# A change to a kernel

A Trainium2 kernel in raw Bass. Each change is traced through the code before it is run; then its result is given, and at the end why.

## The inputs

From the reference program:

~~~python
kernel_name = 'mk_seq_preln_d1_jaxref_r8_dd3721'
_drawn_inputs = setup_inputs
def setup_inputs(seed: int=0):
    np.random.seed(seed)
    _w = jnp.asarray
    def _L0_attn_setup():
        import jax, jax.numpy as jnp
        import numpy as np
        B, L, D_IN, D_OUT, H, WIN = (1, 256, 128, 128, 16, 64)
        D_H = D_OUT // H
        key = jax.random.key(seed)
        ks = jax.random.split(key, 5)
        s = 0.02
        return {'x': jax.random.normal(ks[0], (B, L, D_IN), dtype=jnp.float32), 'Wq': jax.random.normal(ks[1], (D_IN, D_OUT), dtype=jnp.float32) * s, 'Wk': jax.random.normal(ks[2], (D_IN, D_OUT), dtype=jnp.float32) * s, 'Wv': jax.random.normal(ks[3], (D_IN, D_OUT), dtype=jnp.float32) * s, 'Wo': jax.random.normal(ks[4], (D_OUT, D_IN), dtype=jnp.float32) * s}
    _L0_attn_in = _L0_attn_setup()
    def _L0_ffn_setup():
        import jax, jax.numpy as jnp
        import numpy as np
        TOP_K = 2
        CAPACITY_FACTOR = 1.0
        key = jax.random.key(seed)
        ks = jax.random.split(key, 4)
        sl, bs, hs, ffn, E = (256, 8, 128, 512, 8)
        x = jax.random.normal(ks[0], (sl, bs, hs), dtype=jnp.float32)
        w_router = jax.random.normal(ks[1], (hs, E), dtype=jnp.float32) * 0.02
        w1 = jax.random.normal(ks[2], (E, hs, ffn), dtype=jnp.float32) * 0.02
        w2 = jax.random.normal(ks[3], (E, ffn, hs), dtype=jnp.float32) * 0.02
        bias = jnp.zeros((1, 1, hs), dtype=jnp.float32)
        return {'x': x, 'w_router': w_router, 'w1': w1, 'w2': w2, 'bias': bias}
    _L0_ffn_in = _L0_ffn_setup()
    _d = {'L0_attn_x': _L0_attn_in['x'], 'L0_attn_Wq': _L0_attn_in['Wq'], 'L0_attn_Wk': _L0_attn_in['Wk'], 'L0_attn_Wv': _L0_attn_in['Wv'], 'L0_attn_Wo': _L0_attn_in['Wo'], 'L0_ffn_w_router': _L0_ffn_in['w_router'], 'L0_ffn_w1': _L0_ffn_in['w1'], 'L0_ffn_w2': _L0_ffn_in['w2'], 'L0_ffn_bias': _L0_ffn_in['bias']}
    _x0 = _d['L0_attn_x']
    _d['L0_attn_x'] = jax.random.normal(jax.random.fold_in(jax.random.key(seed), 1), (8, 1024, 128), dtype=_x0.dtype)
    del _x0
    return _d
def setup_inputs(seed=0):
    import zlib
    import numpy as np
    out = dict(_drawn_inputs(seed))
    spreads = {'L0_ffn_bias': (0.0, 0.1)}
    factors = {'L0_attn_Wq': 8.0,
     'L0_attn_Wk': 8.0,
     'L0_attn_Wv': 8.0,
     'L0_attn_Wo': 7.971,
     'L0_ffn_w_router': 5.303,
     'L0_ffn_w1': 4.756,
     'L0_ffn_w2': 4.689}
    for name, (base, spread) in spreads.items():
        noise = np.random.default_rng([zlib.crc32(name.encode()), seed]).standard_normal(out[name].shape)
        drawn = base * np.exp(spread * noise) if base else spread * noise
        out[name] = jnp.asarray(drawn.astype(out[name].dtype))
    for name, factor in factors.items():
        out[name] = (out[name] * factor).astype(out[name].dtype)
    return out
~~~

## The kernel

This version passes the check below. Parts that the changes do not touch are left out, as marked.

~~~python
import concourse.bass as bass
from concourse import mybir
from contextlib import ExitStack
F32 = mybir.dt.float32
F32R = mybir.dt.float32r
BF16 = mybir.dt.bfloat16
I32 = mybir.dt.int32
U32 = mybir.dt.uint32
ALU = mybir.AluOpType
ACT = mybir.ActivationFunctionType
AX = mybir.AxisListType
BATCH, SEQ, D = 8, 1024, 128
H, DH, WIN = 16, 8, 64
E, TOPK, F = 8, 2, 512
T = BATCH * SEQ
CAP = TOPK * T // E
P = 128
NTILE = T // P
NPAIR = NTILE // 2
PAIRS_PER_SEQ = SEQ // (2 * P)
GROUP = SEQ // P
NGROUP = NTILE // GROUP
BLK = WIN
UNITS = 8
HP = H // 2
QUADS = 4
HQ = H // QUADS
VW = 2 * DH + 2
ROW = D + E + 1
SPP = CAP // P
LEAD = 3
FRONT = 4
NEG = -1.0e30
EPS = 1e-5
MAGIC = float(0x5F3759DF)
LOWEST = -104.0
FC = F // P
ROUTED_AT = PAIRS_PER_SEQ - 2
START = 2
CHUNKS = SPP // 4
ADDED = 16 * 4 * CHUNKS // 2
def moe_block_kernel(nc, x, wq, wk, wv, wo, w_router, w1, w2, bias, out):
    ctx = ExitStack()
    with ctx:
        def sb(name, shape, dt=F32):
            return ctx.enter_context(nc.sbuf_tensor(name, shape, dt))
        def sem(name):
            return ctx.enter_context(nc.semaphore(name))
        slots_dram = nc.dram_tensor("slots_dram", (E * CAP, ROW), F32, kind="Internal").ap()
        rows_sb = sb("rows_sb", [P, FRONT + NTILE, ROW])
        logits_sb = sb("logits_sb", [P, FRONT + NTILE, E])
        wq_sb = sb("wq_sb", [P, D])
        wk_sb = sb("wk_sb", [P, D])
        wv_sb = sb("wv_sb", [P, D])
        wo_sb = sb("wo_sb", [HP * DH, 2, D])
        wr_sb = sb("wr_sb", [P, E])
        bias_sb = sb("bias_sb", [P, D])
# ... lines 58 to 70 stand in the diff
        veps = sb("veps", [P, 4])
        rs_i = sb("rs_i", [P, 4], I32)
        rs_a = sb("rs_a", [P, 4])
        rs_y = sb("rs_y", [P, 4])
        xn = sb("xn", [P, 2, D])
        xn2 = sb("xn2", [P, 2, D])
# ... lines 77 to 85 stand in the diff
        rden = sb("rden", [P, 2, 2 * HP])
        ctx_sb = sb("ctx_sb", [P, 2, 3 * HP, DH])
        ctxT = sb("ctxT", [HP * DH, 2, 2, 2, BLK])
        xbias = sb("xbias", [P, 2, 2, D])
        r_m = sb("r_m", [P, GROUP])
        r_sh = sb("r_sh", [P, GROUP, E])
        r_ex = sb("r_ex", [P, GROUP, E])
        r_t = sb("r_t", [P, GROUP, E])
        r_oh = sb("r_oh", [P, 2, GROUP, E])
        r_sel = sb("r_sel", [P, GROUP + 1, E], BF16)
        r_pos = sb("r_pos", [P, GROUP, E])
        r_cnt = sb("r_cnt", [P, E])
        send_rows = sb("send_rows", [P, GROUP, ROW])
# ... lines 99 to 104 stand in the diff
        y_sb = sb("y_sb", [P, 2, 4, D])
        with nc.sbuf_tensor("x_sb", [P, FRONT + NTILE + 2 * 3, D], F32) as x_sb:
            pass
        hT = sb("hT", [P, 2, FC, 4 * P])
        bank = [ctx.enter_context(nc.psum_tensor(f"bank{i}", [P, 512], F32)) for i in range(8)]
        scores = bank[0:4]
        pt_ps = bank[4]
        o_ps = bank[5:7]
        misc = bank[7]
        last_rows = rows_sb[:, FRONT + NTILE - GROUP:, :]
        last_normed = rows_sb[:, FRONT + NTILE - 2:, 0:D]
        COUNTS = 256
        CTX_T, ATT = 0, 256
        def ctx_view(s):
            return o_ps[s][:, 0:2 * HP * VW].rearrange("p (j c) -> p j c", c=VW)
# ... lines 120 to 125 stand in the diff
        s_xn = sem("s_xn")
        s_xn2 = sem("s_xn2")
        s_xnT = sem("s_xnT")
        s_xnT_sb = sem("s_xnT_sb")
        s_qk = sem("s_qk")
        s_q_sb = sem("s_q_sb")
        s_k01_sb = sem("s_k01_sb")
        s_k23_sb = sem("s_k23_sb")
        s_v = sem("s_v")
        s_v_sb = sem("s_v_sb")
        s_qbd = sem("s_qbd")
# ... lines 137 to 161 left out
        s_turn_pool = sem("s_turn_pool")
        s_turn_dve = sem("s_turn_dve")
        s_scat = sem("s_scat")
# ... lines 165 to 173 left out
        f_gelu = sem("f_gelu")
        f_y = sem("f_y")
        f_y_sb = sem("f_y_sb")
        f_add = [sem(f"f_add{i}") for i in range(2)]
        f_added = sem("f_added")
        block = ctx.enter_context(nc.Block())
        def walk(engine, pair):
            with engine.Fori(1, PAIRS_PER_SEQ) as n:
                pair(n)
            with engine.Fori(1, BATCH) as b:
                with engine.Fori(0, ROUTED_AT) as i:
# ... lines 185 to 190 stand in the diff
            sp.dma_start(x_sb[:, FRONT:FRONT + 16, :], xr[:, 0:16, :]).then_inc(ld_x[0], 16)
            for src, dst in ((wq, wq_sb), (wk, wk_sb), (wv, wv_sb), (w_router, wr_sb)):
                sp.dma_start(dst[:, :], src).then_inc(ld_w, 16)
            wo4 = wo.rearrange("(j two d) n -> two j d n", two=2, d=DH)
            for two in range(2):
                for j in range(HP):
                    sp.dma_start(wo_sb[j * DH:(j + 1) * DH, two, :], wo4[two, j]).then_inc(ld_w, 16)
            sp.dma_start(bias_sb[:, :], bias.rearrange("a b d -> (a b) d").to_broadcast([P, D])).then_inc(ld_w, 16)
            sp.dma_start(x_sb[:, FRONT + 16:FRONT + NTILE, :], xr[:, 16:NTILE, :]).then_inc(ld_x[1], 16)
            sp.wait_ge(c_pool, 20)
            for e in range(E):
                sp.dma_start(slots_dram[e * CAP:(e + 1) * CAP, :].rearrange("(p j) w -> p (j w)", p=P),
                             empty_rows[:, :, :].rearrange("p j w -> p (j w)")).then_inc(d_init, 16)
            sp.dma_start(out[T:T + CAP, :].rearrange("(p j) w -> p j w", p=P),
                         empty_rows[:, :, 0:D]).then_inc(d_init, 16)
            out_tiles = out[0:T, :].rearrange("(t p) d -> p t d", p=P)
            def keep_rows(n):
                sp.wait_ge(s_xn2, n + 1)
                sp.dma_start(rows_sb[:, bass.ds(2 * n, 2), 0:D], xn2[:, :, :]).then_inc(s_rows, 16)
            def stage(g, n):
                sp.wait_ge(s_rows, START + 16 * (n + 1))
                sp.sem_inc(s_turn_sp, 1)
                sp.wait_ge(s_slot, g + 1)
                sp.dma_start(send_rows[:, :, :],
                             rows_sb[:, bass.ds(FRONT + g * GROUP, GROUP), :]).then_inc(s_send, 16)
            def put_out(n):
                sp.wait_ge(s_xbias, n + 1)
                sp.dma_start(out_tiles[:, bass.ds(2 * n, 2), :],
                             xbias[:, bass.ds(n % 2, 1)].rearrange("p o s d -> p (o s) d")).then_inc(s_out, 16)
# ... lines 220 to 231 left out
            def load_weights(e, r):
                sp.dma_start(w1_sb[:, r:r + 1, :], w1_e[:, bass.ds(e, 1), :]).then_inc(ld_e[r], 16)
                sp.dma_start(w2_sb[:, r:r + 1, :, :], w2_e[:, bass.ds(e, 1)]).then_inc(ld_e[r], 16)
            def load_slots(e, r):
                for c in range(CHUNKS):
                    sp.dma_start(xg[:, r:r + 1, 4 * c:4 * c + 4, :].rearrange("p o j w -> p o (j w)"),
                                 slots_e[:, bass.ds(e, 1), 4 * c * ROW:4 * (c + 1) * ROW]).then_inc(ld_g[r][c], 16)
# ... lines 239 to 244 left out
            load_slots(1, 1)
            with sp.Fori(1, E // 2) as ee:
                for r in range(2):
                    sp.wait_ge(f_y, CHUNKS * (2 * ee - 1 + r))
                    sp.sem_inc(s_turn_sp, 1)
                    load_weights(2 * ee + r, r)
                    for i in range(2):
                        sp.wait_ge(f_add[i], ADDED * (2 * ee - 1 + r))
                        sp.sem_inc(s_turn_sp, 1)
                    load_slots(2 * ee + r, r)
        @block.gpsimd
# ... lines 256 to 303 stand in the diff
                        pool.indirect_dma_start(
                            out=slots_dram,
                            out_offset=bass.IndirectOffsetOnAxis(ap=slot_id[:, k, j:j + 1].bitcast(U32), axis=0),
                            in_=rows[:, j, :],
                            in_offset=None, bounds_check=E * CAP - 1, oob_is_err=False).then_inc(s_scat, 16)
            def pair(n, g=None):
                pool.wait_ge(s_q_sb, n + 2)
                pool.wait_ge(s_scores, UNITS * n + 4)
                spread_queries(n + 1, 0)
                if g is not None:
                    pool.wait_ge(s_send, 16 * g + 16)
                    pool.sem_inc(s_turn_pool, 1)
# ... lines 316 to 318 left out
            def leave(n):
                pool.wait_ge(s_x2, START + 2 * n + 2)
                pool.wait_ge(s_out, START + 16 * n)
                pool.tensor_tensor(out=xbias[:, bass.ds(n % 2, 1)].rearrange("p o s d -> p (o s) d"),
                                   in0=x_sb[:, bass.ds(2 * n + FRONT, 2), :],
                                   in1=bias_sb[:, :].unsqueeze(1).to_broadcast([P, 2, D]),
                                   op=ALU.add).then_inc(s_xbias, 1)
            pool.wait_ge(c_dve, 2)
            pool.wait_ge(s_q_sb, 1)
# ... lines 328 to 332 left out
            with pool.Fori(1, PAIRS_PER_SEQ) as n:
# ... lines 334 to 336 left out
            with pool.Fori(1, BATCH) as b:
                for i in range(PAIRS_PER_SEQ):
                    n = b * PAIRS_PER_SEQ + i
# ... lines 340 to 343 left out
                pool.sem_inc(s_sent, 1)
# ... lines 345 to 348 left out
            def add_results(ee, r):
                for c in range(CHUNKS):
                    pool.wait_ge(f_y_sb, 2 + (2 * ee + r) * CHUNKS + c + 1)
                    pool.sem_inc(s_turn_pool, 1)
                    pool.wait_ge(d_init, 16 * (E + 1))
                    for k in range(4):
                        pool.indirect_dma_start(
                            out=out,
                            out_offset=bass.IndirectOffsetOnAxis(
                                ap=xg[:, r, 4 * c + k, ROW - 1:ROW].bitcast(U32), axis=0),
                            in_=y_sb[:, c % 2, k, :],
                            in_offset=None, bounds_check=T + CAP - 1, oob_is_err=True,
                            compute_op=ALU.add).then_inc(f_add[c % 2], 16)
                pool.wait_ge(f_add[0], ADDED * (2 * ee + r + 1))
                pool.sem_inc(s_turn_pool, 1)
                pool.wait_ge(f_add[1], ADDED * (2 * ee + r + 1))
                pool.sem_inc(f_added, 1)
            pool.wait_ge(s_out, START + 16 * NPAIR)
            with pool.Fori(0, E // 2) as ee:
                for r in range(2):
# ... lines 369 to 390 stand in the diff
                def put(half, ring, windows, t):
                    v = v_sb[half, bass.ds(ring, 1), windows, :, 0:2 * DH].rearrange("p o w j c -> p (o w) j c")
                    tile = misc[half, t * P:(t + 1) * P].rearrange("p (j c) -> p j c", j=HP).unsqueeze(1)
                    return nc.scalar.activation(v, tile.to_broadcast([BLK, windows.stop - windows.start, HP, 2 * DH]),
                                                ACT.Copy)
                put(low, m % 2, slice(0, 2), 0)
                put(low, m % 2, slice(2, 4), 1)
                put(high, m % 2, slice(1, 3), 0)
                put(high, m % 2, slice(3, 4), 1)
                put(high, (m + 1) % 2, slice(0, 1), 1).then_inc(s_v_sb, 1)
            def exps(n, k):
                act.wait_ge(s_max, UNITS * n + k + 1)
                for c in range(4):
                    last = nc.scalar.activation(probs[:, k % 4, c, :], scores[k % 4][:, c * P:(c + 1) * P], ACT.Exp,
                                                bias=negmax[:, k % 4, c:c + 1])
                last.then_inc(s_exp, 1)
            def context_T(n, s):
                act.wait_ge(s_ctxT, 2 * n + s + 1)
                nc.scalar.activation(ctxT[:, s, :, :, :],
                                     o_ps[s][0:HP * DH, CTX_T:CTX_T + 2 * P].rearrange(
                                         "p (b h q) -> p h b q", b=2, h=2), ACT.Copy).then_inc(s_ctxT_sb, 1)
            def router_T(n):
                act.wait_ge(s_xn2T, START + n + 1)
                nc.scalar.activation(xn2T[:, :], misc[:, 0:2 * P], ACT.Copy).then_inc(s_xn2T_sb, 1)
            def gate_exps(g):
                act.wait_ge(s_shift, g + 1)
                nc.scalar.activation(r_ex[:, :, :], r_sh[:, :, :], ACT.Exp).then_inc(s_rexp, 1)
            def pair(n, g=None, first=False):
                for k in range(UNITS):
                    if k + LEAD < UNITS:
                        exps(n, k + LEAD)
                    else:
                        exps(n + 1, k + LEAD - UNITS)
# ... lines 424 to 430 stand in the diff
                        gate_exps(g)
                    if k == 5:
                        router_T(n)
                    if k == 6:
                        context_T(n, 0)
            act.wait_ge(c_dve, 2)
            query_key(0)
            values(0)
            for k in range(LEAD):
                exps(0, k)
# ... lines 441 to 446 left out
            def slots_hi(q, c):
                act.wait_ge(f_xT, q + 1)
                nc.scalar.activation(xT_hl[:, c % 2, 0, :], pt_ps[:, :], ACT.Copy).then_inc(f_xT_hi, 1)
# ... lines 450 to 462 left out
        def _(dve):
            class Chain:
                def __init__(self, base):
                    self.base, self.steps = base, 0
# ... lines 467 to 469 left out
                def wait(self):
                    dve.wait_ge(dve_chain, self.base + self.steps)
            def norms(chain, first, second, steps, normed=xn2):
                tiles = [x_sb[:, bass.ds(2 * a + FRONT + s, 1), :].rearrange("p o d -> p (o d)")
# ... lines 474 to 477 left out
                for step in steps:
                    if step > 0:
                        chain.wait()
                    if step == 0:
                        for i, t in enumerate(tiles):
                            last = nc.vector.bn_stats(stats[:, i, :], t)
                        chain.mark(last)
                    elif step == 1:
                        nc.vector.tensor_tensor(out=mean, in0=stats[:, 0:w, 1], in1=stats[:, 0:w, 4], op=ALU.add)
                        nc.vector.tensor_tensor(out=v, in0=stats[:, 0:w, 2], in1=stats[:, 0:w, 5], op=ALU.add)
                        chain.mark(nc.vector.tensor_tensor(out=diff, in0=stats[:, 0:w, 1], in1=stats[:, 0:w, 4],
                                                           op=ALU.subtract))
                    elif step == 2:
                        nc.vector.tensor_scalar(mean, mean, 0.5, None, ALU.mult)
                        nc.vector.tensor_scalar(v, v, 1.0 / D, EPS, ALU.mult, ALU.add)
                        chain.mark(nc.vector.scalar_tensor_tensor(out=diff, in0=diff, scalar=0.25, in1=diff,
                                                                  op0=ALU.mult, op1=ALU.mult))
                    elif step == 3:
                        chain.mark(nc.vector.tensor_tensor(out=v, in0=v, in1=diff, op=ALU.add))
# ... lines 497 to 499 left out
                    elif step == 5:
                        chain.mark(nc.vector.tensor_scalar(y.bitcast(I32), rs_i[:, 0:w], -1.0, MAGIC, ALU.mult, ALU.add))
                    elif step < 15 and step % 3 == 0:
                        chain.mark(nc.vector.scalar_tensor_tensor(out=a, in0=y, scalar=-0.5, in1=y,
                                                                  op0=ALU.mult, op1=ALU.mult))
                    elif step < 15 and step % 3 == 1:
                        chain.mark(nc.vector.tensor_tensor(out=a, in0=a, in1=v, op=ALU.mult))
                    elif step < 15:
                        chain.mark(nc.vector.scalar_tensor_tensor(out=y, in0=a, scalar=1.5, in1=y,
                                                                  op0=ALU.add, op1=ALU.mult))
                    else:
                        i = 0
                        for which, dst, done in ((first, xn, s_xn), (second, normed, s_xn2)):
                            if which is None:
                                continue
                            for s in range(2):
                                last = nc.vector.tensor_scalar(dst[:, s, :], tiles[i], meanvar[:, i, 0:1],
                                                               rs_y[:, i:i + 1], ALU.subtract, ALU.mult)
                                i += 1
                            last.then_inc(done, 1)
            ALL = range(16)
            def prep_T(m):
                dve.wait_ge(s_xnT, m + 1)
# ... lines 523 to 534 stand in the diff
                                        AX.X, ALU.max, negate=True).then_inc(s_max, 1)
            def probs_T(n, k):
                dve.wait_ge(s_pt, UNITS * n + k + 1)
                nc.vector.tensor_copy(probsT[:, k % 2, :, :].rearrange("p c j -> p (c j)"),
                                      pt_ps[:, :]).then_inc(s_pt_sb, 1)
            def normalise(chain, n, s):
                dve.wait_ge(s_pv, UNITS * n + 4 * s + 4)
                o = ctx_view(s)
                chain.mark(nc.vector.reciprocal(rden[:, s, :], o[:, :, 2 * DH]))
                chain.wait()
                for par in range(2):
                    q = slice(par * BLK, (par + 1) * BLK)
                    last = nc.vector.tensor_tensor(out=ctx_sb[q, s, 0:2 * HP, :], in0=o[q, :, par * DH:(par + 1) * DH],
                                                   in1=rden[q, s, :].unsqueeze(2).to_broadcast([BLK, 2 * HP, DH]),
                                                   op=ALU.mult)
                last.then_inc(s_ctx, 1)
            def residual(n, s):
                dve.wait_ge(s_att, 2 * n + s + 1)
                t = x_sb[:, bass.ds(2 * n + FRONT + s, 1), :].rearrange("p o d -> p (o d)")
                nc.vector.tensor_tensor(out=t, in0=o_ps[s][:, ATT:ATT + D], in1=t, op=ALU.add).then_inc(s_x2, 1)
            def logits(n):
                dve.wait_ge(s_lg, n + 1)
                nc.vector.tensor_copy(logits_sb[:, bass.ds(2 * n, 2), :].rearrange("p t e -> p (t e)"),
                                      misc[:, 0:2 * E]).then_inc(s_lg_sb, 1)
            def pick(chain, k, part):
                rank = erank[:, :].unsqueeze(1).to_broadcast([P, GROUP, E])
                over_e = r_m[:, :].unsqueeze(2).to_broadcast([P, GROUP, E])
                chain.wait()
                if part == "others":
                    chain.mark(nc.vector.scalar_tensor_tensor(out=r_pos[:, :, :], in0=r_oh[:, 0, :, :], scalar=-1.0e9,
                                                              in1=r_sh[:, :, :], op0=ALU.mult, op1=ALU.add))
                elif part == "largest":
                    chain.mark(nc.vector.tensor_reduce(r_m[:, :], r_pos[:, :, :], AX.X, ALU.max))
# ... lines 568 to 573 left out
                elif part == "ranks":
                    chain.mark(nc.vector.tensor_tensor(out=r_t[:, :, :], in0=r_t[:, :, :], in1=rank, op=ALU.mult))
                elif part == "first":
                    chain.mark(nc.vector.tensor_reduce(r_m[:, :], r_t[:, :, :], AX.X, ALU.max))
                else:
                    chain.mark(nc.vector.tensor_tensor(out=r_oh[:, k, :, :], in0=rank, in1=over_e, op=ALU.is_equal))
            def shift(chain, g, part):
                lg = logits_sb[:, bass.ds(FRONT + g * GROUP, GROUP), :]
                if part == 0:
                    chain.mark(nc.vector.tensor_reduce(r_m[:, :], lg, AX.X, ALU.max))
                elif part == 1:
                    chain.wait()
                    chain.mark(nc.vector.tensor_tensor(out=r_sh[:, :, :], in0=lg,
                                                       in1=r_m[:, :].unsqueeze(2).to_broadcast([P, GROUP, E]),
# ... lines 588 to 592 left out
            def gates(chain, g, part):
                if part == 0:
                    chain.wait()
                    nc.vector.tensor_tensor(out=r_sel[:, 0:GROUP, :], in0=r_oh[:, 0, :, :], in1=r_oh[:, 1, :, :],
                                            op=ALU.add).then_inc(s_sel, 1)
                    dve.wait_ge(s_rexp, g + 1)
                    chain.mark(nc.vector.tensor_reduce(r_m[:, :], r_ex[:, :, :], AX.X, ALU.add))
# ... lines 600 to 602 left out
                else:
                    chain.wait()
                    nc.vector.tensor_tensor(out=rows_sb[:, bass.ds(FRONT + g * GROUP, GROUP), D:D + E], in0=r_ex[:, :, :],
                                            in1=r_m[:, :].unsqueeze(2).to_broadcast([P, GROUP, E]), op=ALU.mult)
            def positions(chain, g, part):
                if part == 0:
                    dve.wait_ge(s_pos, g + 1)
                    pos = misc[:, COUNTS:COUNTS + (GROUP + 1) * E].rearrange("p (t e) -> p t e", e=E)
                    chain.mark(nc.vector.tensor_tensor(out=r_pos[:, :, :], in0=pos[:, 0:GROUP, :],
                                                       in1=r_cnt[:, :].unsqueeze(1).to_broadcast([P, GROUP, E]),
                                                       op=ALU.add))
                    chain.wait()
                    chain.mark(nc.vector.tensor_tensor(out=r_cnt[:, :], in0=pos[:, GROUP, :], in1=r_cnt[:, :],
                                                       op=ALU.add))
                    return
                chain.wait()
                if part == 1:
                    chain.mark(nc.vector.tensor_scalar(r_t[:, :, :], r_pos[:, :, :], float(CAP), float(1 << 20),
                                                       ALU.is_ge, ALU.mult))
                elif part == 2:
                    chain.mark(nc.vector.tensor_tensor(out=r_pos[:, :, :], in0=r_pos[:, :, :], in1=r_t[:, :, :], op=ALU.add))
                elif part == 3:
                    chain.mark(nc.vector.tensor_tensor(out=r_pos[:, :, :], in0=r_pos[:, :, :],
                                                       in1=eslot[:, :].unsqueeze(1).to_broadcast([P, GROUP, E]), op=ALU.add))
                elif part == 4:
                    for k in range(2):
                        last = nc.vector.tensor_tensor(out=r_oh[:, k, :, :], in0=r_oh[:, k, :, :], in1=r_pos[:, :, :],
                                                       op=ALU.mult)
                    chain.mark(last)
                else:
                    dve.wait_ge(s_sent, START + g)
                    for k in range(2):
                        last = nc.vector.tensor_reduce(slot_id[:, k, :], r_oh[:, k, :, :], AX.X, ALU.max)
                    last.then_inc(s_slot, 1)
            def route(chain, g, at):
# ... lines 638 to 643 left out
                elif at == 2:
                    for part in ("others", "largest", "equal"):
                        pick(chain, 1, part)
                elif at == 3:
                    for part in ("ranks", "first", "mark"):
                        pick(chain, 1, part)
                elif at == 4:
                    for part in range(3):
                        gates(chain, g, part)
                elif at == 7:
                    for part in range(6):
# ... lines 655 to 661 stand in the diff
            nc.vector.memset(v_sb[BLK:, 0, 0, :, 0:2 * DH], 0.0)
            nc.vector.memset(r_sel[:, GROUP, :], 0.0)
            nc.vector.memset(r_cnt[:, :], 0.0).then_inc(c_dve, 1)
            for i, free in enumerate((s_x2, s_xn2T, s_lg_sb, s_pt_sb, s_rows, s_out, s_sent, f_added)):
                nc.vector.memset(scratch[:, i:i + 1], 0.0).then_inc(free, START)
            nc.vector.memset(scratch[:, 15:16], 0.0).then_inc(f_y_sb, 2)
            dve.wait_ge(c_dve, 1)
            chain = Chain(0)
            dve.wait_ge(ld_x[0], 16)
            norms(chain, 0, None, ALL)
            dve.wait_ge(c_pool, 8)
# ... lines 673 to 678 stand in the diff
            for k in range(LEAD):
                score_max(0, k)
            norms(chain, 2, -2, range(8))
            PRE = chain.steps
            PRE -= 1
            PER, ROUTE_STEPS = 15 + 2, 2 + 10 + 2 + 6
            def norm_step(chain, n, slot):
                if slot >= 8:
                    norms(chain, n + 3, n - 1, (slot - 8,))
                else:
                    norms(chain, n + 2, n - 2, (slot + 8,))
            def pair(n, g=None, first=False):
                chain = Chain(n * PER + PRE + ROUTE_STEPS * pair.routed + (1 if first else 0))
                for k in range(UNITS):
# ... lines 693 to 709 left out
                    if k == 2:
                        keys(n + 1)
# ... lines 712 to 725 left out
            dve.wait_ge(c_pool, 20)
            with dve.Fori(2, PAIRS_PER_SEQ) as n:
                pair(n)
            with dve.Fori(1, BATCH) as b:
                pair.routed = b - 1
                with dve.Fori(0, ROUTED_AT) as i:
                    pair(b * PAIRS_PER_SEQ + i)
                pair(b * PAIRS_PER_SEQ + ROUTED_AT, b - 1)
                pair.routed = b
                pair(b * PAIRS_PER_SEQ + ROUTED_AT + 1)
# ... lines 736 to 750 left out
            def split_weights(e, r):
                dve.wait_ge(ld_e[r], 16 * (e - r) + 32)
                dve.sem_inc(s_turn_dve, 1)
# ... lines 754 to 761 left out
            def gated(ee, q, c):
# ... lines 763 to 768 left out
                gate = xg[:, r, (c % CHUNKS) * 4:(c % CHUNKS) * 4 + 4, bass.ds(D + 2 * ee + r, 1)]
                nc.vector.tensor_tensor(out=y_sb[:, c % 2, :, :],
                                        in0=o_ps[c % 2][:, :].rearrange("p (k d) -> p k d", k=4),
                                        in1=gate.to_broadcast([P, 4, D]), op=ALU.mult).then_inc(f_y_sb, 1)
# ... lines 773 to 794 left out
        def _(pe):
            mm = nc.tensor.matmul
            def prep_T(m):
                pe.wait_ge(s_xn, m + 1)
                for s in range(2):
                    last = nc.tensor.transpose(misc[:, s * P:(s + 1) * P], xn[:, s, :], ident[:, :])
                last.then_inc(s_xnT, 1)
            def query_key(m):
                pe.wait_ge(s_xnT_sb, m + 1)
                mm(misc[:, 0:2 * P], wq_sb[:, :], xnT[:, :], start=True, stop=True)
                mm(misc[:, 2 * P:4 * P], wk_sb[:, :], xnT[:, :], start=True, stop=True).then_inc(s_qk, 1)
            def values(m):
                pe.wait_ge(s_k01_sb, m + 1)
                pe.wait_ge(s_k23_sb, m + 1)
                for t in range(2):
                    last = mm(misc[:, t * P:(t + 1) * P], xnT[:, t * P:(t + 1) * P], wv_sb[:, :], start=True, stop=True)
                last.then_inc(s_v, 1)
# ... lines 812 to 834 stand in the diff
                pe.wait_ge(s_pt_sb, START + UNITS * n + k)
                for c in range(4):
                    last = nc.tensor.transpose(pt_ps[:, c * P:(c + 1) * P], probs[:, k % 4, c, :], ident[:, :])
                last.then_inc(s_pt, 1)
            def weighted(n, k):
                s, blk, half = k // 4, (k // 2) % 2, k % 2
                pe.wait_ge(s_pt_sb, START + UNITS * n + k + 1)
                if k == 0:
                    pe.wait_ge(s_v_sb, n + 1)
                if k % 4 == 0:
                    pe.wait_ge(s_x2, START + 2 * n - 1 + s)
                for c in range(4):
                    j = 4 * half + c
                    v = v_sb[:, bass.ds(n % 2, 1), 2 * s + blk, j, 0:2 * DH + 1].rearrange("p o c -> p (o c)")
                    last = mm(ctx_view(s)[:, blk * HP + j, 0:2 * DH + 1], probsT[:, k % 2, c, :], v, start=True, stop=True)
                last.then_inc(s_pv, 1)
            def context_T(n, s):
                pe.wait_ge(s_ctx, 2 * n + s + 1)
                for blk in range(2):
                    last = nc.tensor.transpose(o_ps[s][:, CTX_T + blk * P:CTX_T + (blk + 1) * P],
                                               ctx_sb[:, s, blk * HP:(blk + 2) * HP, :].rearrange("p j d -> p (j d)"),
                                               ident[:, :])
                last.then_inc(s_ctxT, 1)
            def project(n, s):
                pe.wait_ge(s_ctxT_sb, 2 * n + s + 1)
                for par in range(2):
                    last = mm(o_ps[s][:, ATT:ATT + D], ctxT[:, s, par, :, :].rearrange("p b q -> p (b q)"),
                              wo_sb[:, par, :], start=(par == 0), stop=(par == 1))
                last.then_inc(s_att, 1)
            def router_T(n, normed=xn2):
                pe.wait_ge(s_xn2, n + 1)
                for s in range(2):
                    last = nc.tensor.transpose(misc[:, s * P:(s + 1) * P], normed[:, s, :], ident[:, :])
                last.then_inc(s_xn2T, 1)
            def router(n):
                for s in range(2):
                    last = mm(misc[:, s * E:(s + 1) * E], xn2T[:, s * P:(s + 1) * P], wr_sb[:, :], start=True, stop=True)
                last.then_inc(s_lg, 1)
            pe.wait_ge(c_pool, 5)
            prep_T(0)
# ... lines 875 to 882 stand in the diff
            def counts(g):
                pe.wait_ge(s_sel, g + 1)
                sel = r_sel[:, :, :].rearrange("p t e -> p (t e)")
                W = (GROUP + 1) * E
                mm(misc[:, COUNTS:COUNTS + W], before[:, :], sel, start=True, stop=False)
                for back in range(1, GROUP + 1):
                    last = mm(misc[:, COUNTS + back * E:COUNTS + W], ones[:, :], sel[:, 0:W - back * E], start=False, stop=(back == GROUP))
                last.then_inc(s_pos, 1)
            def pair(n, g=None, first=False):
                for k in range(UNITS):
# ... lines 893 to 904 left out
                    if k == 1:
                        if not first:
                            context_T(n - 1, 1)
                        query_key(n + 1)
# ... lines 909 to 924 left out
            pe.wait_ge(c_pool, 20)
# ... lines 926 to 940 left out
            def slots_T(ee, c):
                pe.wait_ge(ld_g[c // CHUNKS][c % CHUNKS], 16 * ee + 16)
                for k in range(4):
                    last = nc.tensor.transpose(pt_ps[:, k * P:(k + 1) * P],
                                               xg[:, c // CHUNKS, (c % CHUNKS) * 4 + k, 0:D], ident[:, :])
                last.then_inc(f_xT, 1)
            def hidden(ee, c, first):
# ... lines 948 to 951 left out
                for f in range(FC):
                    if not (first and c == 0):
                        pe.wait_ge(f_gelu, (q - 1) * FC + f + 1)
                    for i, (a, b) in enumerate(PARTS):
                        last = mm(bank[f][:, :], w1_hl[:, r, a, f * P:(f + 1) * P], xT_hl[:, c % 2, b, :],
                                  start=(i == 0), stop=(i == 2))
                    last.then_inc(f_h, 1)
            def results(q, c):
# ... lines 960 to 962 left out
                for k in range(4):
                    for f in range(FC):
                        last = mm(o_ps[c % 2][:, k * D:(k + 1) * D], hT[:, c % 2, f, k * P:(k + 1) * P],
# ... lines 966 to 1005 left out
~~~

## The check

Each version is built for the chip and then run in the instruction-level simulator with its race detector on. The run must end, and the outputs must be finite and agree with the reference within bounds. A version can fail by a data race, a semaphore race, a deadlock, NaN or inf, wrong values, a read of memory that it has not written, or a refusal by the build. The simulator fills memory that was never written with NaN and refuses most reads of bytes that still belong to an earlier tile.

## Change 1, to the kernel above

~~~diff
--- before.py
+++ after.py
@@ -58,13 +58,11 @@
         ident = sb("ident", [P, P])
         headmask = sb("headmask", [P, H])
         quadmask = sb("quadmask", [P, HQ])
-        blocksel = sb("blocksel", [BLK, P], BF16)
-        window = sb("window", [BLK, PAIRS_PER_SEQ, 2, P], BF16)
+        window = sb("window", [BLK, 3, P])
         before = sb("before", [P, P], BF16)
         ones = sb("ones", [P, P], BF16)
         erank = sb("erank", [P, E])
         eslot = sb("eslot", [P, E])
-        empty_rows = sb("empty_rows", [P, SPP, ROW])
         scratch = sb("scratch", [P, 16])
         stats = sb("stats", [P, 4, 6])
         meanvar = sb("meanvar", [P, 4, 2])
@@ -77,9 +75,9 @@
         xn2T = sb("xn2T", [P, 2 * P])
         xnT = sb("xnT", [P, 2 * P])
         qT = sb("qT", [P, 2, 2 * P])
-        kT = sb("kT", [P, 2, QUADS, 5, BLK])
+        kT = sb("kT", [P, QUADS, 4 * PAIRS_PER_SEQ + 1, P])
         v_sb = sb("v_sb", [P, 2, 4, HP, VW])
-        qbd = [sb(f"qbd{s}", [P, 2, HQ, BLK]) for s in range(2)]
+        qbd = [[sb(f"qbd{s}{half}", [P, 2, HQ, BLK]) for half in range(2)] for s in range(2)]
         negmax = sb("negmax", [P, 4, 4])
         probs = sb("probs", [P, 4, 4, P])
         probsT = sb("probsT", [P, 2, 4, P])
@@ -99,6 +97,8 @@
         slot_id = sb("slot_id", [P, 2, GROUP], I32)
         w1_sb = sb("w1_sb", [P, 2, F])
         w2_sb = sb("w2_sb", [P, 2, FC, D])
+        with nc.sbuf_tensor("empty_rows", [P, SPP, ROW], F32) as empty_rows:
+            pass
         xg = sb("xg", [P, 2, SPP, ROW])
         w1_hl = sb("w1_hl", [P, 2, 2, F], F32R)
         xT_hl = sb("xT_hl", [P, 2, 2, 4 * P], F32R)
@@ -120,6 +120,7 @@
         ld_w = sem("ld_w")
         ld_x = [sem(f"ld_x{i}") for i in range(2)]
         c_pool = sem("c_pool")
+        ld_mask = sem("ld_mask")
         c_dve = sem("c_dve")
         dve_chain = sem("dve_chain")
         d_init = sem("d_init")
@@ -185,6 +186,15 @@
                     pair(b * PAIRS_PER_SEQ + i)
                 pair(b * PAIRS_PER_SEQ + ROUTED_AT, b - 1)
                 pair(b * PAIRS_PER_SEQ + ROUTED_AT + 1)
+        def keys_out(copy, m, quads):
+            for g in quads:
+                q = slice(32 * g, 32 * g + 32)
+                blocks = misc[q, 2 * P:4 * P].rearrange("p (t b j) -> p t b j", t=2, b=2)
+                for odd in range(2):
+                    windows = kT[q, g, bass.ds(m % PAIRS_PER_SEQ * 4 + odd, 4), odd * BLK:odd * BLK + BLK]
+                    last = copy(windows.rearrange("p (t w) j -> p t w j", t=2),
+                                blocks[:, :, odd, :].unsqueeze(2).to_broadcast([32, 2, 2, BLK]))
+            return last
         @block.sync
         def _(sp):
             xr = x.rearrange("b (s p) d -> p (b s) d", p=P)
@@ -256,48 +266,48 @@
         def _(pool):
             pool.memset(ident[:, :], 0.0).then_inc(c_pool, 1)
             pool.memset(headmask[:, :], 1.0).then_inc(c_pool, 1)
-            pool.memset(blocksel[:, :], 0.0).then_inc(c_pool, 1)
-            pool.memset(window[:, :, :, :], 0.0).then_inc(c_pool, 1)
+            pool.memset(window[:, :, :], 0.0).then_inc(c_pool, 1)
+            pool.memset(before[:, :], 1.0).then_inc(c_pool, 1)
             pool.wait_ge(c_pool, 4)
             pool.affine_select(out=ident[:, :], in_=ident[:, :], compare_op=ALU.not_equal, fill=1.0, base=0,
                                pattern=[[-1, P]], channel_multiplier=1).then_inc(c_pool, 1)
             pool.affine_select(out=headmask[:, :], in_=headmask[:, :], compare_op=ALU.is_ge, fill=0.0, base=0,
                                pattern=[[-DH, H]], channel_multiplier=1).then_inc(c_pool, 1)
-            pool.affine_select(out=blocksel[:, :], in_=blocksel[:, :], compare_op=ALU.not_equal, fill=1.0,
-                               base=0, pattern=[[0, 2], [-1, BLK]], channel_multiplier=1).then_inc(c_pool, 1)
+            pool.affine_select(out=before[:, :], in_=before[:, :], compare_op=ALU.is_gt, fill=0.0, base=0,
+                               pattern=[[1, P]], channel_multiplier=-1).then_inc(c_pool, 1)
             pool.wait_ge(c_pool, 7)
             pool.affine_select(out=headmask[:, :], in_=headmask[:, :], compare_op=ALU.is_ge, fill=0.0,
                                base=DH - 1, pattern=[[DH, H]], channel_multiplier=-1).then_inc(c_pool, 1)
-            for blk in range(2):
+            for w, blk in enumerate((0, 1, 0)):
                 own, other = slice(blk * BLK, blk * BLK + BLK), slice((1 - blk) * BLK, (1 - blk) * BLK + BLK)
-                pool.affine_select(out=window[:, :, blk, own], in_=window[:, :, blk, own], compare_op=ALU.is_ge,
-                                   fill=NEG, base=0, pattern=[[0, PAIRS_PER_SEQ], [-1, BLK]],
-                                   channel_multiplier=1).then_inc(c_pool, 1)
-                pool.affine_select(out=window[:, :, blk, other], in_=window[:, :, blk, other], compare_op=ALU.is_gt,
-                                   fill=NEG, base=0, pattern=[[0, PAIRS_PER_SEQ], [1, BLK]],
-                                   channel_multiplier=-1).then_inc(c_pool, 1)
-            pool.wait_ge(c_pool, 12)
-            pool.memset(window[:, 0, 0, BLK:], NEG).then_inc(c_pool, 1)
+                pool.affine_select(out=window[:, w, own], in_=window[:, w, own], compare_op=ALU.is_ge,
+                                   fill=NEG, base=0, pattern=[[-1, BLK]], channel_multiplier=1).then_inc(c_pool, 1)
+                pool.affine_select(out=window[:, w, other], in_=window[:, w, other], compare_op=ALU.is_gt,
+                                   fill=NEG, base=0, pattern=[[1, BLK]], channel_multiplier=-1).then_inc(c_pool, 1)
+            pool.wait_ge(c_pool, 14)
+            pool.memset(window[:, 2, BLK:], NEG).then_inc(c_pool, 1)
             def late_constants():
                 pool.memset(empty_rows[:, :, :], 0.0).then_inc(c_pool, 1)
-                pool.memset(before[:, :], 1.0).then_inc(c_pool, 1)
                 pool.iota(rows_sb[:, FRONT:FRONT + NTILE, ROW - 1].bitcast(I32), pattern=[[P, NTILE]], base=0,
                           channel_multiplier=1).then_inc(c_pool, 1)
                 pool.iota(erank[:, :], pattern=[[-1, E]], base=E, channel_multiplier=0,
                           allow_small_or_imprecise_dtypes=True).then_inc(c_pool, 1)
                 pool.iota(eslot[:, :], pattern=[[CAP, E]], base=0, channel_multiplier=0,
                           allow_small_or_imprecise_dtypes=True).then_inc(c_pool, 1)
-                pool.wait_ge(c_pool, 18)
+                pool.wait_ge(c_pool, 19)
                 pool.iota(empty_rows[:, :, ROW - 1].bitcast(I32), pattern=[[1, SPP]], base=T,
                           channel_multiplier=SPP).then_inc(c_pool, 1)
-                pool.affine_select(out=before[:, :], in_=before[:, :], compare_op=ALU.is_gt, fill=0.0, base=0,
-                                   pattern=[[1, P]], channel_multiplier=-1).then_inc(c_pool, 1)
             def spread_queries(m, s):
                 q = qT[:, bass.ds(m % 2, 1), s * P:(s + 1) * P].rearrange("p o (b q) -> p (o b) q", b=2)
-                pool.tensor_tensor(out=qbd[s][:, :, :, :],
-                                   in0=q.unsqueeze(2).to_broadcast([P, 2, HQ, BLK]),
-                                   in1=quadmask[:, :].unsqueeze(1).unsqueeze(3).to_broadcast([P, 2, HQ, BLK]),
-                                   op=ALU.mult).then_inc(s_qbd, 1)
+                for half in range(2):
+                    f = slice(half * P // 2, (half + 1) * P // 2)
+                    pool.tensor_tensor(out=qbd[s][half][f, :, :, :],
+                                       in0=q[f].unsqueeze(2).to_broadcast([P // 2, 2, HQ, BLK]),
+                                       in1=quadmask[f, :].unsqueeze(1).unsqueeze(3).to_broadcast(
+                                           [P // 2, 2, HQ, BLK]),
+                                       op=ALU.mult).then_inc(s_qbd, 1)
+                    pool.wait_ge(s_qbd, 2 * (2 * m + s) + half + 1)
+                pool.sem_inc(s_turn_pool, 1)
             def send(rows, tiles):
                 for j in tiles:
                     for k in range(2):
@@ -369,22 +379,21 @@
                     add_results(ee, r)
         @block.scalar
         def _(act):
+            act.wait_ge(c_pool, 15)
+            act.wait_ge(c_dve, 1)
+            for g in range(QUADS):
+                other = slice(BLK, P) if g < QUADS // 2 else slice(0, BLK)
+                of_pairs = kT[other, g, 0:4 * PAIRS_PER_SEQ, :].rearrange("p (i b) j -> p i b j", b=2)
+                for blk in range(2):
+                    act.dma_start(of_pairs[:, 1 - blk:, blk, :],
+                                  window[:, blk:blk + 1, :].to_broadcast([BLK, 2 * PAIRS_PER_SEQ - (1 - blk), P])
+                                  ).then_inc(ld_mask, 16)
+                act.dma_start(kT[other, g, 0, :], window[:, 2, :]).then_inc(ld_mask, 16)
             def query_key(m):
                 act.wait_ge(s_qk, m + 1)
                 nc.scalar.activation(qT[:, bass.ds(m % 2, 1), :].rearrange("p o q -> p (o q)"),
                                      misc[:, 0:2 * P], ACT.Copy, scale=float(DH) ** -0.5).then_inc(s_q_sb, 1)
-                for g in range(QUADS // 2):
-                    q = slice(32 * g, 32 * g + 32)
-                    last = nc.scalar.activation(
-                        kT[q, bass.ds(m % 2, 1), g, 0:4, :].rearrange("p o (b t) j -> p (o t) b j", t=2),
-                        misc[q, 2 * P:4 * P].rearrange("p (t b j) -> p t b j", t=2, b=2), ACT.Copy)
-                last.then_inc(s_k01_sb, 1)
-            def query_key_next(n):
-                act.wait_ge(s_k01_sb, n + 1)
-                act.wait_ge(s_k23_sb, n + 1)
-                nc.scalar.activation(kT[:, bass.ds((n + 1) % 2, 1), :, 4, :].rearrange("p o g j -> p (o g) j"),
-                                     kT[:, bass.ds(n % 2, 1), :, 3, :].rearrange("p o g j -> p (o g) j"), ACT.Copy)
-                query_key(n + 1)
+                keys_out(nc.scalar.copy, m, range(QUADS // 2)).then_inc(s_k01_sb, 1)
             def values(m):
                 act.wait_ge(s_v, m + 1)
                 low, high = slice(0, BLK), slice(BLK, P)
@@ -424,7 +433,7 @@
                     if k == 1 and not first:
                         context_T(n - 1, 1)
                     if k == 1:
-                        query_key_next(n)
+                        query_key(n + 1)
                     if k == 3:
                         values(n + 1)
                     if k == 3 and g is not None:
@@ -523,12 +532,7 @@
                 nc.vector.tensor_copy(xnT[:, :], misc[:, 0:2 * P]).then_inc(s_xnT_sb, 1)
             def keys(m):
                 dve.wait_ge(s_q_sb, m + 1)
-                for g in range(QUADS // 2, QUADS):
-                    q = slice(32 * g, 32 * g + 32)
-                    last = nc.vector.tensor_copy(
-                        kT[q, bass.ds(m % 2, 1), g, 0:4, :].rearrange("p o (b t) j -> p (o t) b j", t=2),
-                        misc[q, 2 * P:4 * P].rearrange("p (t b j) -> p t b j", t=2, b=2))
-                last.then_inc(s_k23_sb, 1)
+                keys_out(nc.vector.tensor_copy, m, range(QUADS // 2, QUADS)).then_inc(s_k23_sb, 1)
             def score_max(n, k):
                 dve.wait_ge(s_scores, UNITS * n + k + 1)
                 nc.vector.tensor_reduce(negmax[:, k % 4, :], scores[k % 4][:, :].rearrange("p (c j) -> p c j", c=4),
@@ -655,7 +659,7 @@
                         positions(chain, g, part)
             nc.vector.memset(x_sb[:, 0:FRONT, :], 0.0)
             nc.vector.memset(x_sb[:, FRONT + NTILE:, :], 0.0)
-            nc.vector.memset(kT[:, :, :, :, :], 0.0)
+            nc.vector.memset(kT[:, :, :, :], 0.0)
             nc.vector.memset(ones[:, :], 1.0)
             nc.vector.memset(ctx_sb[:, :, 2 * HP:, :], 0.0)
             nc.vector.memset(v_sb[:, :, :, :, 2 * DH:], 1.0)
@@ -673,6 +677,12 @@
             nc.vector.tensor_reduce(quadmask[:, :], headmask[:, :].rearrange("p (g h) -> p h g", g=QUADS),
                                     AX.X, ALU.add).then_inc(c_dve, 1)
             prep_T(0)
+            for s in range(2):
+                for half in range(2):
+                    other = slice((1 - half) * BLK, (2 - half) * BLK)
+                    one_hot = ident[other, other].unsqueeze(1).to_broadcast([BLK, 2 * HQ, BLK])
+                    last = nc.vector.tensor_copy(qbd[s][half][other, :, :, :].rearrange("p b h q -> p (b h) q"), one_hot)
+            last.then_inc(c_dve, 1)
             keys(0)
             dve.wait_ge(s_xnT, 1)
             norms(chain, 1, None, ALL)
@@ -812,23 +822,17 @@
             def score(m, k):
                 s, blk, half = k // 4, (k // 2) % 2, k % 2
                 if k % 4 == 0:
-                    pe.wait_ge(s_qbd, 2 * m + s + 1)
+                    pe.wait_ge(s_qbd, 2 * (2 * m + s + 1))
                 if k == 0:
                     pe.wait_ge(s_k01_sb, m + 1)
                     pe.wait_ge(s_k23_sb, m + 1)
-                seq_pair = bass.ds(m % PAIRS_PER_SEQ, 1) if s == 0 else slice(1, 2)
-                mask = window[:, seq_pair, blk, :].to_broadcast([BLK, 4, P])
-                out_ps = scores[k % 4]
-                mm(out_ps[:, :].rearrange("p (c j) -> p c j", c=4), blocksel[:, :], mask, start=True, stop=False)
                 for c in range(4):
                     j = 4 * half + c
                     h = 2 * j % HQ
-                    even, odd = s, (4, 2, 2, 3)[2 * s + blk]
-                    keys = kT[:, bass.ds(m % 2, 1), 2 * j // HQ, even:odd + 1:odd - even, :]
-                    last = mm(out_ps[:, c * P:(c + 1) * P],
-                              qbd[s][:, blk, h:h + 2, :].rearrange("p h q -> p (h q)"),
-                              keys.rearrange("p o b j -> p (o b) j"),
-                              start=False, stop=(c == 3))
+                    keys = kT[:, 2 * j // HQ, bass.ds(m % PAIRS_PER_SEQ * 4 + 2 * s + blk, 1), :]
+                    last = mm(scores[k % 4][:, c * P:(c + 1) * P],
+                              qbd[s][half][:, blk, h:h + 2, :].rearrange("p h q -> p (h q)"),
+                              keys.rearrange("p o j -> p (o j)"), start=True, stop=True)
                 last.then_inc(s_scores, 1)
             def probs_T(n, k):
                 pe.wait_ge(s_exp, UNITS * n + k + 1)
@@ -875,8 +879,8 @@
             pe.wait_ge(ld_w, 16 * 21)
             query_key(0)
             values(0)
-            pe.wait_ge(c_dve, 1)
-            pe.wait_ge(c_pool, 13)
+            pe.wait_ge(c_dve, 3)
+            pe.wait_ge(ld_mask, 16 * 3 * QUADS)
             for k in range(LEAD):
                 score(0, k)
             pe.wait_ge(s_v_sb, 1)
~~~

### Trace

1. Hunks in order.
 - Buffers: `blocksel` is removed; `window` becomes F32 `[BLK, 3, P]`; `empty_rows` moves to a `with` that frees its space before `xg`; `kT` becomes `[P, QUADS, 33, P]`; `qbd` becomes four tensors.
 - Semaphore `ld_mask` is new.
 - `keys_out` is shared by Activation and Vector.
 - Pool: constants are reordered, `late_constants` shortened, and `spread_queries` split into halves with waits.
 - Activation: 12 mask DMAs; `query_key_next` removed.
 - Vector: `keys` goes through `keys_out`, and one-hot copies fill the other half of `qbd`.
 - PE: the mask matmul is dropped, each score is one matmul, and the start waits become `c_dve` 3 and `ld_mask` 192.

2. Mathematics of the score. The contraction has 128 rows. Quads 0 and 1 keep keys in partitions 0..63 (32g..32g+31), and the mask sits in `other` = 64..127. Quads 2 and 3 are the reverse. For `half` 0, j = 0..3 gives 2j//4 = 0,0,1,1, so g is 0 or 1. For `half` 1, g is 2 or 3. `qbd[s][half]` holds queries in f = half*64.., and the one-hot goes into slice((1-half)*64, (2-half)*64): 64..127 for half 0, 0..63 for half 1. These match the mask partitions.
 Do quad 0's queries avoid quad 1's rows? For g=0, kT rows 32..63 are zero from the Vector memset, and `keys_out` writes only rows 32g..32g+31. So quad 1's query rows meet zeros.
 The one-hot repeats ident[other, other] over 2*HQ = 8 heads. Row r contributes mask[r, key] to column (h, q=r). This equals the old `blocksel` product.

3. Key layout. `keys_out` for `odd`: windows start at 4*(m%4)+odd, four of them, in half odd*64. `blocks[:, :, odd]` has [32, t=2, 64], broadcast to w=2, so window index = 4m+odd+2t+w. For odd=0, block 2t goes to the first half of windows 4m+2t and 4m+2t+1. For odd=1, block 2t+1 goes to the second half of windows 4m+1+2t and 4m+2+2t.
 Window 4m+2s+blk is read with blk 0: first half holds block 2s of pair m, second half holds the odd block of t=s-1 with w=1, that is 4m+1+2(s-1)+1 = 4m+2s, the preceding block. For s=0 it is pair m-1's t=1, w=1: 4(m-1)+4 = 4m. Blk 1 holds blocks 2s and 2s+1, own in the second half.
 These agree with the weighted product: the old columns for (s=0, blk 0) were slots 0 and 4 (next pair's copy of the previous slot 3), and the values put even blocks low and odd blocks high.
 The maximum window is 12+1+3 = 16, so the window dimension 4*4+1 = 17 suffices (PAIRS_PER_SEQ is 1024/256 = 4, and the size is 17, not the 33 of step 1). `bass.ds(m%4*4+odd, 4)` reaches at most 16. In bounds.

4. Mask content. The old window had, in each `seq_pair` entry, mask 0 for blk 0 and 1 for blk 1; entry 0 of blk 0 had NEG in the second half. The new `window[:, 2]` is the blk 0 mask with `BLK:` NEG. DMA: blk 0 takes `of_pairs[:, 1:, 0]`, windows 2,4,..14, 7 entries, count 2*4-1 = 7. Blk 1 takes windows 1,3..15, 8 entries. Window 0 receives `window[:, 2]`. Window 16 has no mask but is never scored (maximum 12+2+1 = 15). The old kernel used entry 1 for s=1, the plain mask; that agrees.
 At a sequence start, window 0's second half key rows hold zeros, since odd blocks write windows 1..16 only, and NEG is added. Old behaviour added NEG to the previous sequence's scores; exp is 0 in both. Finite.

5. Does fp32 precision allow NEG added in one fp32 matmul? Query·key plus 1*NEG gives about -1e30, and allowed elements add 0*NEG = -0 products and one 0. Result is exact enough. Operands are F32 on both sides; legal.

6. DMA access patterns. Destination `kT[other, g, ...]` has partition dim first, 64 partitions, then windows stepping within the row. The source broadcasts in dim 1 with step 0, allowed for a source. Both inner runs are 128 contiguous floats. Act issues HWDGE with no cast.

7. Ordering of masks. Pool counts on `c_pool`: four memsets give 4, three selects give 7, headmask's second gives 8, six window selects give 14, the memset gives 15. Act waits 15: `window` complete. Pool `wait 14` before the last memset orders it after the selects of w=2. Window selects run after wait 7, after the window memset. `late_constants` now adds empty_rows 16, rows_sb 17, erank 18, eslot 19, wait 19, iota 20. The printed waits of `c_pool, 20` still mean all constants. The empty_rows iota comes after its memset by wait 19. `before` select follows wait 4, which covers its memset; complete at 7.
 PE waits `c_pool, 5` before the first transpose with `ident`. Is value 5 certain to be ident's select? Pool increments follow the in-order queue; the same wait stands unchanged for an ident select issued fifth. Previously the count was the same. Vector waits `c_pool, 8` for headmask, also unchanged in position.

8. kT memset against the DMA. Act waits `c_dve, 1`. Who increments c_dve first? Vector's memset of `r_cnt` comes after the kT memset and gives 1. Vector finishes in queue order, so 1 covers kT. `dve.wait_ge(c_dve, 1)` follows, so later Vector writes are ordered too. Previously PE waited c_dve 1; now 3: quadmask gives 2, one-hot gives 3. Pool's and Act's waits at 2 remain at quadmask. The other three one-hot copies carry no increment, but Vector completes in order, so the last covers them.
 Does `keys_out` by Act write kT after the memset? Act's `act.wait_ge(c_dve, 1)` covers it, on partitions disjoint from the masks for the same g.

9. First `spread_queries(0, s)`. Pool writes qbd[s][half][f], the Vector one-hot writes the complement; disjoint. The one-hot reads `ident`, complete at c_pool 5; Vector has waited 8. `ident[other, other]` starts at the same quadrant as the output. Pool reads of quadmask follow c_dve 2.

10. Semaphore counts on s_qbd. m=0, s=0: waits 1, 2; s=1: 3, 4; formula 2*(2m+s)+half+1. PE waits 2*(2m+s+1): 2 and 4. The order of calls must be s=0, s=1 alternately; the printed `pair` calls `spread_queries(n+1, 0)`, and the s=1 call is in lines left out. The extra wait follows each half's increment, and `sem_inc(s_turn_pool, 1)` follows the two halves. Could `pool.wait_ge(s_qbd, ...)` race with PE's wait? All increments are Pool's, in order, so a threshold is met by one increment. Does the s_turn_pool addition disturb a waiter? Printed lines only increment it.

11. WAR on qbd. Rewriting qbd[0] for n+1 waits `s_scores, UNITS*n+4`: scores 0..3 of pair n done, both halves read. s=1's wait is in unseen lines and unchanged.

12. WAR on kT, the place most at risk, since the old ring of two by pair is now a ring of four pairs in the sequence. `keys_out` for m=n+1 writes windows 4m'..4m'+4. For odd=1 the range reaches 4m'+4, which is the next pair's first window; odd=0 writes 4m'..4m'+3. Pair n's scores read 4n'..4n'+3. Writing pair n+1 therefore overlaps none of pair n's windows when n'<3: window 4n'+4 onward. At n'=3, pair n+1 writes windows 0..4, last read by pairs n-3 and n-2. Scores of pair n read 12..15. No overlap. RAW: scores of m wait s_k01_sb and s_k23_sb at m+1. The previous block for window 4m was written by pair m-1, earlier on the same queues.
 Window 16 is written at n'=3 and never read. WAW between key writes is on the same engine, four pairs apart, with the waits through PE between them. Synchronisation with old readers: `query_key(n+1)` waits s_qk n+2; PE issued that matmul in pair n after scores of earlier pairs, and matmuls complete in program order.

13. Removing `query_key_next` drops Act's waits s_k01_sb and s_k23_sb at n+1. They guarded reading kT slot 3, which no longer happens. misc reuse: PE `values` waits both at m+1, kept. Does Act read misc at the same time as Vector? `keys` waits s_q_sb m+1, posted after Act's read of misc columns 0..255, while Act then reads quads 0 and 1 (partitions 0..63) and Vector reads 64..127: different quadrants of one bank. The old split was the same by partition, and the Trainium skill's PSUM page says different quadrants do not collide.

14. Does `keys_out`'s four-dimensional pattern pass? windows p,t,w,j on 32 partitions; input [32,2,2(step 0),64]. Three free dims, as the old copy used up to three or so. `nc.scalar.copy(out, in)` and `tensor_copy` are both standard forms. `windows` for a `bass.ds` slice rearranged "(t w)" splits the window dim; stride 128. With dynamic m, `m % PAIRS_PER_SEQ * 4 + odd` is a register expression, as before in the seq_pair mask.

15. `empty_rows` freed under later tensors. `xg` is 2*16*137*4 = 17,536 bytes (SPP = 2048/128 = 16, ROW = 137); empty_rows is 8,768 bytes, the start of xg, i.e. xg[:, 0]. Writers: late memset and iota; readers: sync's `d_init` DMAs. Then `load_slots(0, 0)` overwrites xg[:, 0] in left-out lines. Are the reads of empty_rows finished first? Slot contents can be loaded only after scatters, and scatters into `slots_dram` need the d_init fills to have landed; add_results' wait `d_init, 16*(E+1)` covers the out fill, which is the ninth DMA and also reads empty_rows. But that wait lies on Pool, after xg is loaded. Is the ninth read ordered before load_slots? The ninth DMA's completion is not shown to be waited by sync before load_slots(0,0); sends probably wait on d_init, but at which count lies in left-out lines 316–348 and 239–244. If the scatter wait is 16*E, it cannot be told apart from the ninth's increments, a semaphore race, so 16*(E+1) is the only sound threshold. The printed add_results uses it, which favours closure.

16. Space. kT grows from 2*4*5*64*4 = 10,240 to 4*17*128*4 = 34,816, +24,576. qbd goes from 2*2,048 to 4*2,048, +4,096. window falls from 4*2*128*2 = 2,048 to 1,536; blocksel releases 256; empty_rows releases 8,768. Net about +19,136 bytes.
 Large items printed: x_sb's region (freed before hT) 74*128*4 = 37,888; rows_sb 68*137*4 = 37,264; logits_sb 2,176; weights 4*512 + wo 1,024; probs 8,192; probsT 4,096; v_sb 2*4*8*18*4 = 4,608; xbias 2,048; send_rows 4,384; w1_sb 4,096; w2_sb 4,096; xg 17,536; w1_hl 8,192; xT_hl 8,192; y_sb 4,096; hT 16,384.
 x_sb overlaps y-after tensors: only hT is declared after it, so it needs 37,888 at the top. Sum of printed: 37,264+2,176+3,072+8,192+4,096+4,608+2,048+4,384+8,192+17,536+16,384+4,096 = 112,048; with kT 34,816 and qbd 8,192, 155,056; with x_sb 37,888, 192,944. Small ones follow: bias 512, ident 512, window 1,536, xn 1,024, xn2 1,024, xn2T 1,024, xnT 1,024, qT 2,048, ctx_sb 1,536, ctxT 1,024, r_ items about 1,750, before/ones 512 and others under 1,500, about 15,000. Total near 207,900 against about 208 KiB, margin about 5 KiB.

17. Sum in bytes of the small ones: wr 32, bias 512, ident 512, headmask 64, quadmask 16, window 1,536, before 256, ones 256, erank 32, eslot 32, scratch 64, stats 96, meanvar 32, veps/rs 64, xn 1,024, xn2 1,024, xn2T 1,024, xnT 1,024, qT 2,048, negmax 64, rden 128, ctx_sb 2*24*8*4 = 1,536, ctxT 2*2*2*64*4 = 2,048 (1,024 above was low), r_m 32, r_sh, r_ex, r_t, r_pos 1,024, r_oh 512, r_sel 144, r_cnt 32, slot_id 64. Total 15,232. 192,944 + 15,232 = 208,176; about 4,600 bytes remain. Every declaration between the printed ends is shown, so the total is nearly complete, and it fits.

18. Weighing. Mask, key windows, counts and orders agree, and the space closes by a thin margin. The riskiest new access is `xg` laid over `empty_rows`, closed as far as printed by the d_init threshold `16 * (E + 1)`, with sync's own wait out of view. The one-hot `qbd` halves are closed by `c_dve, 3`. A pass is the forecast; the residual risk is a race on that overlay.

Verdict before the run: it passes the check (chance of passing: 73 in 100).

### Result

The version failed with a data race.

~~~text
RaceCondition: Serialization hazard (Pool instruction with Q7 core 4 reading SBUF partitions 64-79 then Pool instruction with Q7 core 0 reading SBUF partitions 64-79): the earlier instruction completes at semaphore $146 >= 128 and engine Pool has only waited for $146 >= 0 when the current instruction issues; two Q7 cores both reading, or both writing, the same 16 SBUF partitions at the same time can corrupt data and hang the Pool engine (seen on trn2 hardware). Make the Pool engine wait for the earlier instruction's completion before it issues the current one.
Earlier instruction:
I-729 :  PL DMACopy out=[dt.float32@slots_dram_set:[[137, 16384], [1, 137]]] in=[dt.float32@send_rows_set+411:[[1096, 128], [1, 137]], dt.uint32@slot_id_set+11:[[16, 128], [1, 1]], R[Pool_val_16383_727]] queue=qPoolDynamic mode=Copy oob_is_err=False cce_op=AluOpType.bypass single_packet=False ant_dge_precooked=False  update:S[s_scat]+=16
Current instruction:
I-741 :  PL TensorTensor wait:S[s_qbd]>=R[Pool_tmp_738] out=[dt.float32@qbd11_set+32768:[[512, 64], [1, 512]]] in=[dt.float32@qT_set+32896:[[512, 64], [64, 2], [0, 4], [1, 64]], dt.float32@quadmask_set+256:[[4, 64], [0, 2], [1, 4], [0, 64]]] op=AluOpType.mult  update:S[s_qbd]++1
~~~

## Trying a fix

The message pairs a scatter in `send` (I-729, a DMA of all 128 partitions, core 4 on 64-79) with `spread_queries` writing `qbd11` (I-741, start partition 64, so core 0 takes 64-79). Offset 11 in `slot_id` is k=1, j=3: eight scatters of 16 make the 128 on `s_scat`, of which Pool has waited for 0. The change's `half` loop moved the second product to partition 64; the former product started at 0 and kept the core mapping. Its `s_qbd` waits say nothing of a DMA. One repair is to await every issued scatter before the next product on partitions 64-127. Placing it at the end of `send` covers both s and later tiles. The group base is 256 * (b - 1), each tile adds 32, and b must be BATCH for the group after the loop.

~~~diff
--- before.py
+++ after.py
@@ -317,4 +317,6 @@
                             in_=rows[:, j, :],
                             in_offset=None, bounds_check=E * CAP - 1, oob_is_err=False).then_inc(s_scat, 16)
+                pool.wait_ge(s_scat, 32 * GROUP * (b - 1) + 32 * (tiles[-1] + 1))
+                pool.sem_inc(s_turn_pool, 1)
             def pair(n, g=None):
                 pool.wait_ge(s_q_sb, n + 2)
@@ -353,4 +355,5 @@
                 pool.wait_ge(s_scat, 16 * TOPK * GROUP * b)
                 pool.sem_inc(s_sent, 1)
+            b = BATCH
             leave(NPAIR - 1)
             pool.wait_ge(s_slot, NGROUP)
~~~

After the wait no scatter is in flight when a product starts at partition 64, and the threshold equals everything issued, so later increments are ordered after it. Scatters need no further Pool work, so no deadlock is expected. The count assumes that the left-out calls of `send` take tiles in ascending batches from 0, eight per group, which offset 11 at count 128 supports. The overlay of `xg` on `empty_rows` remains the main second risk. Chance of passing: 77 in 100.

The patched version passed the check.

The pass bears out the count `32 * GROUP * (b - 1) + 32 * (tiles[-1] + 1)` and the guess at the left-out calls of `send` on which it rests; the patched version was not run on a chip. The wait cures the fault and keeps the split halves. It gives up the overlap of the scatters with the next Pool work, the product at partition 0 included. A wait for the issued scatters between the halves in `spread_queries` would be narrower, but it was not run and would need the count of scatters issued by then.

## Why change 1 failed

In a Pool compute instruction the Q7 cores count from the operand's start partition; that two cores both reading, or both writing, the same 16 partitions need a completion wait comes from the message. The Trainium skill's GPSIMD page adds that consecutive Pool instructions are no barrier between cores. Before the change the product began at partition 0, so each core met its own 16. A chip is at risk too: the hazard is real on trn2.

The trace in hindsight. Steps 9 and 10 went wrong. Step 9 closed on "disjoint", which settles which bytes of `qbd` are written, not which Q7 core handles 64-127. Step 10 examined `pool.wait_ge(s_qbd, 2 * (2 * m + s) + half + 1)` only as a matter of semaphore counts and the order of increments, and never asked which Q7 cores the wait keeps apart. Step 18 then summed up that the orders agree, which is false for the scatters and the second product. Steps 16 and 17 also count 512 bytes too many: only three weights of 512 bytes, `wq_sb`, `wk_sb` and `wv_sb`, are declared, and `bias_sb` is counted in step 17; the conclusion that the tensors fit stands.

The start in `slice(half * P // 2, (half + 1) * P // 2)`, set beside the 128-partition `slot_id[:, k, j:j + 1]` of `send`, shows the mismatch.

The risk that the trace weighed most, the overlay of `xg` on `empty_rows`, was not the fault reported. The patched version leaves that overlay as it was and passes.

To carry over. When a Pool compute instruction is narrowed to start at a partition other than 0, map its Q7 cores from that start and check that every earlier Pool instruction, indirect DMAs included, in which another core reads the same 16 partitions that it reads, or writes the same 16 that it writes, has been covered by a wait or an explicit drain of Pool. Check in the same way that a later Pool instruction that reaches those partitions through another core waits for the narrowed one.
